# A change to a kernel

A Trainium2 kernel in Tile for eight cores. Each change is traced through the code before it is run; then its result is given, and at the end why.

## The inputs

From the reference program:

~~~python
kernel_name = 'mk_adaln_d1_jaxref_r4_8f7cc7'
_drawn_inputs = setup_float32
def setup_float32(seed: int=0):
    np.random.seed(seed)
    _w = jnp.asarray
    def _L0_attn_setup():
        import jax, jax.numpy as jnp
        import numpy as np
        import math
        DIM = 256
        H = 16
        DK = DIM // H
        SEG = 128
        NN = 2
        DIL = 4
        B, L = (2, 2048)
        def _attn(q, k, v):
            scores = jnp.einsum('bshqd,bshkd->bshqk', q, k) / math.sqrt(q.shape[-1])
            a = jax.nn.softmax(scores, axis=-1)
            return jnp.einsum('bshqk,bshkd->bshqd', a, v)
        key = jax.random.key(0)
        ks = jax.random.split(key, 9)
        scale = 1.0 / math.sqrt(DIM)
        def lin(k):
            return jax.random.normal(k, (DIM, DIM), jnp.float32) * scale
        return {'x': jax.random.normal(ks[0], (B, L, DIM), jnp.float32), 'Wq': lin(ks[1]), 'bq': jnp.zeros((DIM,), jnp.float32), 'Wk': lin(ks[2]), 'bk': jnp.zeros((DIM,), jnp.float32), 'Wv': lin(ks[3]), 'bv': jnp.zeros((DIM,), jnp.float32), 'Wo': lin(ks[4]), 'bo': jnp.zeros((DIM,), jnp.float32)}
    _L0_attn_in = _L0_attn_setup()
    def _L0_ffn_setup():
        import jax, jax.numpy as jnp
        import numpy as np
        B, N, D, E, R, K = (4, 512, 256, 8, 64, 2)
        key = jax.random.key(0)
        ks = jax.random.split(key, 5)
        scale = 0.02
        return {'x': jax.random.normal(ks[0], (B, N, D), dtype=jnp.float32), 'gate_w': jax.random.normal(ks[1], (D, E), dtype=jnp.float32) * scale, 'Wu': jax.random.normal(ks[2], (E, D, R), dtype=jnp.float32) * scale, 'Wv': jax.random.normal(ks[3], (E, D, R), dtype=jnp.float32) * scale, 'Wo': jax.random.normal(ks[4], (E, R, D), dtype=jnp.float32) * scale}
    _L0_ffn_in = _L0_ffn_setup()
    _L0_c = _w((lambda *s: np.random.randn(*s).astype(np.float32) * 0.05)(8, 256))
    _L0_wmod = _w((lambda *s: np.random.randn(*s).astype(np.float32) * 0.05)(256, 6 * 256) * 256 ** (-0.5))
    _d = {'L0_attn_x': _L0_attn_in['x'], 'L0_attn_Wq': _L0_attn_in['Wq'], 'L0_attn_bq': _L0_attn_in['bq'], 'L0_attn_Wk': _L0_attn_in['Wk'], 'L0_attn_bk': _L0_attn_in['bk'], 'L0_attn_Wv': _L0_attn_in['Wv'], 'L0_attn_bv': _L0_attn_in['bv'], 'L0_attn_Wo': _L0_attn_in['Wo'], 'L0_attn_bo': _L0_attn_in['bo'], 'L0_ffn_gate_w': _L0_ffn_in['gate_w'], 'L0_ffn_Wu': _L0_ffn_in['Wu'], 'L0_ffn_Wv': _L0_ffn_in['Wv'], 'L0_ffn_Wo': _L0_ffn_in['Wo'], 'L0_c': _L0_c, 'L0_wmod': _L0_wmod}
    _x0 = _d['L0_attn_x']
    _d['L0_attn_x'] = jax.random.normal(jax.random.fold_in(jax.random.key(0), 1), (8, 2048, 256), dtype=_x0.dtype)
    del _x0
    return _d
def setup_float32(seed=0):
    import zlib
    import numpy as np
    out = dict(_drawn_inputs(seed))
    spreads = {'L0_attn_bq': (0.0, 0.8),
     'L0_attn_bk': (0.0, 0.8),
     'L0_attn_bv': (0.0, 0.1),
     'L0_attn_bo': (0.0, 0.332)}
    factors = {'L0_ffn_gate_w': 8.0, 'L0_ffn_Wu': 8.0, 'L0_ffn_Wv': 8.0, 'L0_ffn_Wo': 8.0}
    for name, (base, spread) in spreads.items():
        noise = np.random.default_rng([zlib.crc32(name.encode()), seed]).standard_normal(out[name].shape)
        drawn = base * np.exp(spread * noise) if base else spread * noise
        out[name] = jnp.asarray(drawn.astype(out[name].dtype))
    for name, factor in factors.items():
        out[name] = (out[name] * factor).astype(out[name].dtype)
    return out
def setup_inputs():
    return {k: jnp.asarray(v).astype(jnp.bfloat16) for k, v in setup_float32(0).items()}
~~~

## The kernel

This version passes the check below.

~~~python
import ml_dtypes
import numpy as np
import concourse.bass as bass
from concourse import mybir
from concourse.libnrt import (
    PhysicalAddress,
    get_dma_mask_from_physical,
    logical_to_physical_core_id,
)
BF = mybir.dt.bfloat16
F32 = mybir.dt.float32
U32 = mybir.dt.uint32
ACT = mybir.ActivationFunctionType
ALU = mybir.AluOpType
AX = mybir.AxisListType
ENG = mybir.EngineType
ALL = ("core_a", "core_b", "hbm")
NSEG, NH, DK = 16, 16, 16
OFFS = (-2, 1, -1, 2)
EPS = 1e-5
CHUNKS = ((0, 4), (4, 4), (8, 4), (12, 1), (13, 3))
BATCH = {39: (0, 1), 57: (2, 3)}
X2B = 3
def input_shard_spec():
    return {
        "L0_attn_x": (ALL, None, None),
        "L0_c": (ALL, None),
    }
def kernel(tc, ins, outs):
    nc = tc.nc
    out = outs[0]
    x_d = ins["L0_attn_x"]
    V, S, G, T = nc.vector, nc.scalar, nc.gpsimd, nc.tensor
    bf = ml_dtypes.bfloat16
    sel_np = np.zeros((8, 4, 128), np.float32)
    for m in range(4):
        for e in range(2):
            sel_np[2 * m + e, m, 64 * e:64 * e + 64] = 1.0
    cst_np = np.zeros((128, 12), np.float32)
    p = np.arange(128)
    cst_np[:, 0] = (p // 16) % 2 == 0
    cst_np[:, 1] = (p // 16) % 2 == 1
    cst_np[:, 2] = EPS
    cst_np[:, 4:12] = np.arange(8)[None, :]
    idn = np.concatenate([np.eye(128), 0.25 * np.eye(128)], axis=1)
    ident_d = nc.inline_tensor(idn.astype(bf), "ident")
    sel_d = nc.inline_tensor(sel_np.astype(bf), "sel")
    cst_d = nc.inline_tensor(cst_np, "cst")
    import contextlib
    with contextlib.ExitStack() as ex:
        cp = ex.enter_context(tc.sbuf_pool(name="const", bufs=1))
        wk = ex.enter_context(tc.sbuf_pool(name="work", bufs=2))
        psS = ex.enter_context(tc.psum_pool(name="psS", bufs=4))
        psO = ex.enter_context(tc.psum_pool(name="psO", bufs=2))
        psM = ex.enter_context(tc.psum_pool(name="psM", bufs=2))
        rp = ex.enter_context(tc.tile_pool(name="rp", bufs=1, space=bass.MemoryType.DRAM))
        dr = ex.enter_context(tc.tile_pool(name="dr", bufs=2, space=bass.MemoryType.DRAM))
        def const(shape, dt, name):
            return cp.tile(shape, dt, name=name)
        x_sb = const([128, NSEG, 256], BF, "x_sb")
        c_col = const([128, 2], BF, "c_col")
        wmod = const([128, 2, 1536], BF, "wmod")
        wq = const([128, 2, 256], BF, "wq")
        wkk = const([128, 2, 256], BF, "wkk")
        wv = const([128, 2, 256], BF, "wv")
        wo = const([128, 2, 256], BF, "wo")
        bcols = const([128, 4, 2], BF, "bcols")
        bo_b = const([128, 256], BF, "bo_b")
        gw = const([128, 2, 8], BF, "gw")
        wu = const([128, 2, 8, 64], BF, "wu")
        wvf = const([128, 2, 8, 64], BF, "wvf")
        wof = const([128, 4, 256], BF, "wof")
        cst = const([128, 12], F32, "cst")
        idt = const([128, 2, 128], BF, "idt")
        sel = const([8, 4, 128], BF, "sel")
        ident, ident4 = idt[:, 0], idt[:, 1]
        mE, mO, epsc = cst[:, 0:1], cst[:, 1:2], cst[:, 2:3]
        iota8 = cst[:, 4:12]
        bq, bk, bv, bo_c = (bcols[:, i] for i in range(4))
        wz = const([128, 256], BF, "wz")
        G.memset(wz[:], 0.0)
        pwz = psM.tile([128, 512], F32, name="pwz", tag="m")
        for _ in range(18):
            T.matmul(pwz[:, 0:256], wz[:, 0:128], wz[:], start=True, stop=True)
        D = nc.sync.dma_start
        wmod_d = ins["L0_wmod"].rearrange("(k p) n -> p k n", p=128)
        def load_x(g):
            D(x_sb[:, g * 4:(g + 1) * 4, :],
              x_d[0, g * 512:(g + 1) * 512, :].rearrange("(t p) c -> p t c", p=128))
        def load_w(t, n):
            D(t[:], ins["L0_attn_" + n].rearrange("(k p) n -> p k n", p=128))
        S.dma_start(c_col[:], ins["L0_c"][0, :].rearrange("(k p) -> p k", p=128))
        S.dma_start(cst[:], cst_d[:])
        load_x(0)
        S.dma_start(wmod[:, :, 0:512], wmod_d[:, :, 0:512])
        D(idt[:], ident_d[:].rearrange("p (i q) -> p i q", i=2))
        S.preload_act_table_set("natural_log_exp_and_others")
        load_w(wkk, "Wk")
        for i, n in enumerate(("bq", "bk")):
            S.dma_start(bcols[:, i], ins["L0_attn_" + n].rearrange("(k p) -> p k", p=128))
        load_w(wq, "Wq")
        load_w(wv, "Wv")
        load_x(1)
        D(wmod[:, :, 512:1024], wmod_d[:, :, 512:1024])
        load_w(wo, "Wo")
        D(wmod[:, :, 1024:1536], wmod_d[:, :, 1024:1536])
        for i, n in enumerate(("bv", "bo")):
            D(bcols[:, 2 + i], ins["L0_attn_" + n].rearrange("(k p) -> p k", p=128))
        D(bo_b[:], ins["L0_attn_bo"][:].partition_broadcast(128))
        D(gw[:], ins["L0_ffn_gate_w"].rearrange("(k p) n -> p k n", p=128))
        D(wof[:], ins["L0_ffn_Wo"].rearrange("(m e) r n -> (e r) m n", e=2))
        load_x(2)
        load_x(3)
        for k in range(2):
            D(wu[:, k], ins["L0_ffn_Wu"][:, k * 128:(k + 1) * 128, :].rearrange("e p r -> p e r"))
            D(wvf[:, k], ins["L0_ffn_Wv"][:, k * 128:(k + 1) * 128, :].rearrange("e p r -> p e r"))
        D(sel[:], sel_d[:])
        kT = const([128, 2, 2048], BF, "kT")
        kd = const([128, 2, 19, 2, 32], BF, "kd")
        qEO = const([128, 2, NSEG, 2, 128], BF, "qEO")
        v_sb = const([128, NSEG, NH, 17], BF, "v_sb")
        VD = const([128, NSEG, 4, NH * 17], BF, "VD")
        xT = const([128, NSEG, 2, 128], BF, "xT")
        VDh = VD.rearrange("p s g (h d) -> p s g h d", d=17)
        V.memset(kd[:, :, 0:3, 0], 0.0)
        V.memset(kd[:, :, 16:19, 1], 0.0)
        V.memset(v_sb[:, :, :, 16:17], 1.0)
        def zero_vd(eng, segs):
            for s in segs:
                eng.memset(VD[:, s], 0.0)
                for s_, g in ((0, 0), (0, 2), (1, 0), (14, 3), (15, 1), (15, 3)):
                    if s_ == s:
                        eng.memset(VDh[32 * g:32 * g + 32, s, g, :, 16:17], 1.0)
        zero_vd(V, range(6))
        ec = const([128, 2], F32, "ec")
        rc = const([128, 2], F32, "rc")
        scf = const([128, 2], F32, "scf")
        schl = const([128, 2, 2], BF, "schl")
        schf = const([128, 2, 2], F32, "schf")
        mod = const([128, 12], F32, "mod")
        ca = const([128, 2], F32, "ca")
        cb = const([128, 2], F32, "cb")
        bqkf = const([128, 2, 2], F32, "bqkf")
        bqf, bkf = bqkf[:, 0], bqkf[:, 1]
        S.activation(ec[:], c_col[:], ACT.Exp, scale=-1.0)
        V.tensor_scalar(ec[:], ec[:], 1.0, None, ALU.add)
        V.reciprocal(rc[:], ec[:])
        V.tensor_tensor(scf[:], c_col[:], rc[:], ALU.mult)
        V.tensor_copy(schl[:, :, 0], scf[:])
        V.tensor_tensor(schl[:, :, 1], scf[:], schl[:, :, 0], ALU.subtract)
        def mod_cols(j0, j1):
            pm = psM.tile([128, 512], F32, name="pm", tag="m")
            for j in range(j0, j1):
                for k in range(2):
                    T.matmul(pm[:, 2 * (j - j0):2 * (j - j0) + 2], wmod[:, k, j * 128:(j + 1) * 128], schl[:, k],
                             start=k == 0, stop=k == 1)
            V.tensor_reduce(mod[:, j0:j1], pm[:, 0:2 * (j1 - j0)].rearrange("p (j i) -> p j i", i=2), AX.X, ALU.add)
        mod_cols(0, 4)
        sa, sb = mod[:, 0:2], mod[:, 6:8]
        V.tensor_scalar(ca[:], mod[:, 2:4], 1.0, None, ALU.add)
        def ln_scale(mv, n, name):
            ln = wk.tile([128, n], F32, name=name + "_ln")
            rs = wk.tile([128, n], F32, name=name + "_rs")
            nm = wk.tile([128, n], F32, name=name + "_nm")
            S.activation(ln[:], mv[:, :, 1], ACT.Ln, bias=epsc)
            S.activation(rs[:], ln[:], ACT.Exp, scale=-0.5)
            V.scalar_tensor_tensor(nm[:], mv[:, :, 0], -1.0, rs[:], ALU.mult, ALU.mult)
            return rs, nm
        def ln_apply(eng, src_of, n, mv, name):
            rs, nm = ln_scale(mv, n, name)
            xh = wk.tile([128, n, 256], BF, name=name + "_xh")
            for t in range(n):
                eng.tensor_scalar(xh[:, t], src_of(t), rs[:, t:t + 1], nm[:, t:t + 1], ALU.mult, ALU.add)
            return xh, rs
        def transpose_mod(xh, hT, ct, n, scale, bias, on_act=False):
            pt = psM.tile([128, n * 128], BF, name="pt", tag="m")
            for t in range(n):
                T.transpose(pt[:, t * 128:(t + 1) * 128], xh[:, t, ct * 128:(ct + 1) * 128], ident)
            if on_act:
                S.activation(hT[:, ct], pt[:], ACT.Identity, bias=bias[:, ct:ct + 1], scale=scale[:, ct:ct + 1])
            else:
                V.tensor_scalar(hT[:, ct], pt[:], scale[:, ct:ct + 1], bias[:, ct:ct + 1], ALU.mult, ALU.add)
        clk = dict(pe=0.0, act=0.0)
        def pe(cols):
            clk["pe"] += cols / 2.1
        def stats1(g):
            st = wk.tile([128, 4, 6], F32, name="st1")
            mv = wk.tile([128, 4, 2], F32, name="mv1")
            for t in range(4):
                V.bn_stats(st[:, t], x_sb[:, g * 4 + t])
                V.bn_aggr(mv[:, t], st[:, t])
            return mv
        def qkv(g):
            first = g == 0
            mv = stats1(g)
            if not first:
                zero_vd(G, range(4 * g + 2, min(4 * g + 6, NSEG)))
                yield 1500
            xh, _ = ln_apply(V if first else G, lambda t: x_sb[:, g * 4 + t], 4, mv, "l1")
            yield 4000
            hT = wk.tile([128, 2, 512], BF, name="l1_hT")
            for ct in range(2):
                transpose_mod(xh, hT, ct, 4, ca, sa, on_act=first and ct == 1)
                pe(512)
                if ct == 1:
                    done.add(("t", g))
                yield 300 + 1500 * ct
            if first:
                V.tensor_copy(bqkf[:], bcols[:, 0:2])
            def k_part(ct):
                cs = slice(ct * 128, ct * 128 + 128)
                pk = psM.tile([128, 512], F32, name="pk", tag="m")
                for k in range(2):
                    T.matmul(pk[:], wkk[:, k, cs], hT[:, k], start=k == 0, stop=k == 1)
                pe(1024)
                sl = slice(g * 512, (g + 1) * 512)
                if first:
                    S.activation(kT[:, ct, sl], pk[:], ACT.Identity, bias=bkf[:, ct:ct + 1])
                else:
                    V.tensor_scalar(kT[:, ct, sl], pk[:], bkf[:, ct:ct + 1], None, ALU.add)
                src = kT[:, ct, sl].rearrange("p (n t) -> p n t", t=128)[:, :, 0:128:4]
                eng = V if first else G
                eng.tensor_copy(kd[:, ct, g * 4:g * 4 + 4, 1], src)
                eng.tensor_copy(kd[:, ct, g * 4 + 3:g * 4 + 7, 0], src)
            def q_part(ct):
                cs = slice(ct * 128, ct * 128 + 128)
                pq = psM.tile([128, 512], F32, name="pq", tag="m")
                for k in range(2):
                    T.matmul(pq[:], wq[:, k, cs], hT[:, k], start=k == 0, stop=k == 1)
                pe(1024)
                qt = wk.tile([128, 4, 128], BF, name="qt")
                V.tensor_scalar(qt[:], pq.rearrange("p (n t) -> p n t", t=128), bqf[:, ct:ct + 1], None, ALU.add)
                eng = V
                eng.tensor_scalar(qEO[:, ct, g * 4:g * 4 + 4, 0], qt[:], mE, None, ALU.mult)
                eng.tensor_scalar(qEO[:, ct, g * 4:g * 4 + 4, 1], qt[:], mO, None, ALU.mult)
            def v_part(t2):
                pv = psM.tile([128, 2, 256], F32, name="pv", tag="m")
                for t in range(2):
                    tt = t2 * 2 + t
                    for k in range(2):
                        T.matmul(pv[:, t], hT[:, k, tt * 128:(tt + 1) * 128], wv[:, k], start=k == 0, stop=k == 1)
                pe(1024)
                s0 = g * 4 + t2 * 2
                S.activation(v_sb[:, s0:s0 + 2, :, 0:16], pv.rearrange("p t (h d) -> p t h d", d=16), ACT.Identity)
                clk["act"] += 478
            k_part(0)
            yield 300
            q_part(0)
            done.add(("half", g))
            yield 300
            if not first:
                k_part(1)
                yield 300
                q_part(1)
                yield 300
            for t2 in range(2):
                v_part(t2)
                yield 300
            for gi, off in enumerate(OFFS):
                n0 = max(g * 4, off)
                n1 = min(g * 4 + 4, NSEG + off)
                (S if first and gi % 2 else nc.sync).dma_start(VD[32 * gi:32 * gi + 32, n0 - off:n1 - off, gi, :],
                                                             v_sb[0:128:4, n0:n1].rearrange("p s h d -> p s (h d)"))
            done.add(("v", g))
            if first:
                yield 0
                k_part(1)
                yield 0
                q_part(1)
            done.add(g)
            yield 300
            for t2 in range(2):
                px = psM.tile([128, 2, 2, 128], BF, name="px", tag="m")
                for t in range(2):
                    for k in range(2):
                        T.transpose(px[:, t, k], x_sb[:, g * 4 + t2 * 2 + t, k * 128:(k + 1) * 128], ident)
                pe(512)
                s0 = g * 4 + t2 * 2
                S.activation(xT[:, s0:s0 + 2], px[:], ACT.Identity)
                clk["act"] += 478
                yield 300
        done = set()
        ones = const([128, 128], BF, "ones")
        onesf = const([128, 128], F32, "onesf")
        scb = const([128, 2, 2, 128], BF, "scb")
        bvb = const([128, 2, 128], BF, "bvb")
        bvf = const([128, 2, 2], F32, "bvf")
        gab = const([128, 512], F32, "gab")
        ga, gb = gab[:, 0:256], gab[:, 256:512]
        wo2 = const([128, 2, 272], BF, "wo2")
        wof2 = const([128, 4, 256], BF, "wof2")
        gbo = const([128, 256], F32, "gbo")
        brow = {nv: const([128, 256], F32, f"brow{nv}") for nv in (2, 3, 4)}
        gwf = const([128, 2, 8], F32, "gwf")
        G0 = const([128, 2, 8], F32, "G0")
        Gc = const([128, 2, 8], F32, "Gc")
        Gx = const([128, 2, 16], BF, "Gx")
        wo2T = const([128, 2, 2, 128], BF, "wo2T")
        WG = const([128, 2, 8], F32, "WG")
        gofs = const([128, 4, 16], F32, "gofs")
        def setup():
            G.memset(ones[:], 1.0)
            G.memset(onesf[:], 1.0)
            G.memset(gofs[:], 0.0)
            V.tensor_copy(schf[:], schl[:])
            for k in range(2):
                for i in range(2):
                    V.tensor_scalar(scb[:, k, i], ones[:], schf[:, k, i:i + 1], None, ALU.mult)
            mod_cols(4, 12)
            V.tensor_scalar(cb[:], mod[:, 8:10], 1.0, None, ALU.add)
            yield 700
            for i, col in enumerate((512, 1280)):
                pg = psM.tile([128, 256], F32, name="pg", tag="m")
                for k in range(2):
                    for hl in range(2):
                        T.matmul(pg[:], scb[:, k, hl], wmod[:, k, col:col + 256],
                                 start=k == 0 and hl == 0, stop=k == 1 and hl == 1)
                g1 = wk.tile([128, 256], F32, name="g1", bufs=1)
                g2 = wk.tile([128, 256], F32, name="g2", bufs=1)
                g3 = wk.tile([128, 256], F32, name="g3", bufs=1)
                V.tensor_copy(g3[:], pg[:])
                G.tensor_scalar(g1[:], g3[:], 0.0, 2.0, ALU.is_ge, ALU.mult)
                V.tensor_scalar(g2[:], g3[:], 0.25, None, ALU.max)
                V.scalar_tensor_tensor(g2[:], g3[:], -1.0, g2[:], ALU.mult, ALU.max)
                V.scalar_tensor_tensor(gab[:, i * 256:i * 256 + 256], g1[:], 1.0, g2[:], ALU.subtract, ALU.mult)
                if i == 0:
                    for k in range(2):
                        V.tensor_tensor(wo2[:, k, 0:256], wo[:, k], ga, ALU.mult)
                    G.tensor_tensor(gbo[:], bo_b[:], ga, ALU.mult)
                else:
                    for m in range(4):
                        G.tensor_tensor(wof2[:, m], wof[:, m], gb, ALU.mult)
                pe(1024)
                yield 700
            V.tensor_copy(bvf[:], bcols[:, 2:4])
            for k in range(2):
                V.tensor_scalar(bvb[:, k], ones[:], bvf[:, 0, k:k + 1], None, ALU.mult)
            pb = psM.tile([128, 256], F32, name="pb", tag="m")
            for k in range(2):
                T.matmul(pb[:], bvb[:, k], wo2[:, k, 0:256], start=k == 0, stop=k == 1)
            for nv in (2, 3, 4):
                V.scalar_tensor_tensor(brow[nv][:], pb[:], 1.0 + 0.25 * nv, gbo[:], ALU.mult, ALU.add)
            yield 700
            G.tensor_copy(gwf[:], gw[:])
            for k in range(2):
                V.tensor_scalar(G0[:, k], gwf[:, k], cb[:, k:k + 1], None, ALU.mult)
            pc = psM.tile([128, 64], F32, name="pc", tag="m")
            for k in range(2):
                T.matmul(pc[:, 0:8], onesf[:], G0[:, k], start=k == 0, stop=k == 1)
            for k in range(2):
                V.scalar_tensor_tensor(Gc[:, k], pc[:, 0:8], -1.0 / 256, G0[:, k], ALU.mult, ALU.add)
            V.tensor_copy(Gx[:, :, 0:8], Gc[:])
            V.tensor_tensor(Gx[:, :, 8:16], Gc[:], Gx[:, :, 0:8], ALU.subtract)
            yield 700
            pw2 = psM.tile([128, 2, 2, 128], BF, name="pw2", tag="m")
            for ka in range(2):
                for ko in range(2):
                    T.transpose(pw2[:, ko, ka], wo2[:, ka, ko * 128:(ko + 1) * 128], ident)
            V.tensor_copy(wo2T[:], pw2[:])
            yield 700
            pwg = psM.tile([128, 2, 16], F32, name="pwg", tag="m")
            for ka in range(2):
                for ko in range(2):
                    T.matmul(pwg[:, ka], wo2T[:, ko, ka], Gx[:, ko], start=ko == 0, stop=ko == 1)
            V.tensor_reduce(WG[:], pwg.rearrange("p k (i e) -> p k e i", i=2), AX.X, ALU.add)
            V.tensor_copy(wo2[:, :, 256:264], WG[:])
            V.tensor_tensor(wo2[:, :, 264:272], WG[:], wo2[:, :, 256:264], ALU.subtract)
            gsg = wk.tile([128, 2], F32, name="gsg", bufs=1)
            gac = wk.tile([128, 2], F32, name="gac", bufs=1)
            V.tensor_scalar(gsg[:], mod[:, 4:6], 0.0, 2.0, ALU.is_ge, ALU.mult)
            V.tensor_scalar(gac[:], mod[:, 4:6], 0.25, None, ALU.max)
            V.scalar_tensor_tensor(gac[:], mod[:, 4:6], -1.0, gac[:], ALU.mult, ALU.max)
            V.scalar_tensor_tensor(gac[:], gsg[:], 1.0, gac[:], ALU.subtract, ALU.mult)
            yield 700
            pbc = psM.tile([128, 64], F32, name="pbc", tag="m")
            for ko in range(2):
                for ka in range(2):
                    T.matmul(pbc[:, ko:ko + 1], wo[:, ka, ko * 128:(ko + 1) * 128], bv[:, ka:ka + 1],
                             start=ka == 0, stop=ka == 1)
            bcol = wk.tile([128, 4, 2], F32, name="bcol", bufs=1)
            for i, nv in enumerate((2, 3, 4)):
                V.scalar_tensor_tensor(bcol[:, i], pbc[:, 0:2], 1.0 + 0.25 * nv, bvf[:, 1], ALU.mult, ALU.add)
            G.tensor_tensor(bcol[:, 0:3], bcol[:, 0:3], gac.unsqueeze(1).to_broadcast([128, 3, 2]), ALU.mult)
            G.tensor_copy(bcol[:, 3], sb)
            bbc = wk.tile([128, 4, 2, 128], F32, name="bbc", bufs=1)
            for i in range(4):
                for k in range(2):
                    V.tensor_scalar(bbc[:, i, k], onesf[:], bcol[:, i, k:k + 1], None, ALU.mult)
            yield 2500
            pgc = psM.tile([128, 64], F32, name="pgc", tag="m")
            for i in range(4):
                for k in range(2):
                    T.matmul(pgc[:, i * 8:i * 8 + 8], bbc[:, i, k], (gwf if i == 3 else Gc)[:, k],
                             start=k == 0, stop=k == 1)
            V.tensor_copy(gofs[:, :, 0:8], pgc[:, 0:32].rearrange("p (i e) -> p i e", e=8))
            done.add("setup")
            yield 700
        def scores(s, ct, rg):
            Sp = psS.tile([128, 2, 256], F32, name="Sp", tag="S")
            rows = slice(32 * rg, 32 * rg + 32)
            q = qEO[rows, ct, s].rearrange("p e t -> p (e t)")
            T.matmul(Sp[:, 0], kT[rows, ct, s * 128:(s + 1) * 128], q, start=True, stop=True)
            T.matmul(Sp[:, 1], kd[rows, ct, s + 1:s + 3].rearrange("p a b t -> p (a b t)"), q,
                     start=True, stop=True)
            return Sp
        def probs(Sp):
            P = wk.tile([128, 2, 2, 128], BF, name="P", bufs=6)
            S.activation(P.rearrange("p c e t -> p (c e t)"), Sp.rearrange("p c t -> p (c t)"), ACT.Exp, scale=0.25)
            return P
        def values(O, s, ct, half, r, P):
            for e in range(2):
                j = 2 * r + e
                h = ct * 8 + half * 4 + j
                T.matmul(O[:, j * 85:j * 85 + 17], P[:, 0, e], v_sb[:, s, h, :], start=True, stop=True)
                T.matmul(O[:, j * 85 + 17:j * 85 + 85], P[:, 1, e],
                         VD[:, s, :, h * 17:(h + 1) * 17], start=True, stop=True)
        def log_z(O):
            lz = wk.tile([128, 20], F32, name="lz", bufs=4)
            S.activation(lz[:], O[:, 0:340].rearrange("p (g d) -> p g d", d=17)[:, :, 16], ACT.Ln)
            return lz
        def normalize(O, lz, ct, half, On):
            rz = wk.tile([128, 20], F32, name="rz", bufs=4)
            S.activation(rz[:], lz[:], ACT.Exp, scale=-1.0)
            h0 = (ct * 8 + half * 4) * 16
            V.tensor_tensor(
                On[:, :, h0:h0 + 64].rearrange("p g (j d) -> p j g d", d=16),
                O[:, 0:340].rearrange("p (j g d) -> p j g d", j=4, d=17)[:, :, :, 0:16],
                rz.rearrange("p (j g) -> p j g", j=4).unsqueeze(3).to_broadcast([128, 4, 5, 16]),
                ALU.mult)
        def seg_post(s, On, ch):
            while "setup" not in done:
                yield 1000
            t = s - ch["s0"]
            nv = sum(0 <= s + o < NSEG for o in OFFS)
            xb = wk.tile([128, 256], F32, name="xb")
            G.tensor_tensor(xb[:], x_sb[:, s], brow[nv][:], ALU.add)
            pa = psM.tile([128, 2, 128], F32, name="pa", tag="m")
            aT = wk.tile([128, 2, 128], BF, name="aT")
            for ct in range(2):
                for gi in range(5):
                    T.matmul(pa[:, ct], On[:, gi, ct * 128:(ct + 1) * 128], ident if gi == 0 else ident4,
                             start=gi == 0, stop=gi == 4)
                pe(640)
                if ct == 0:
                    yield 200
            V.tensor_copy(aT[:], pa[:])
            yield 1500
            py = psM.tile([128, 272], F32, name="py", tag="m")
            for ct in range(2):
                T.matmul(py[:], aT[:, ct], wo2[:, ct], start=ct == 0, stop=False)
            for ct in range(2):
                T.matmul(py[:, 256:272], xT[:, s, ct], Gx[:, ct], start=False, stop=ct == 1)
            V.tensor_tensor(ch["x2"][:, t], py[:, 0:256], xb[:], ALU.add)
            V.tensor_tensor(ch["Lg"][:, t], py[:, 256:272], gofs[:, nv - 2], ALU.add)
            st = wk.tile([128, 6], F32, name="st2")
            V.bn_stats(st[:], ch["x2"][:, t])
            V.bn_aggr(ch["mv"][:, t], st[:])
            pe(600)
            yield 1500
            if t == ch["n"] - 1:
                yield from ffn_pre(ch)
                ch["ready"] = True
        def ffn_pre(ch):
            n, x2, last = ch["n"], ch["x2"], ch["last"]
            E = V if last else G
            yield 1200
            xh, rs = ln_apply(E, lambda t: x2[:, t], n, ch["mv"], "l2")
            Lg = ch["Lg"]
            L = wk.tile([128, n, 8], F32, name="L")
            E.tensor_tensor(L[:], Lg[:, :, 0:8], Lg[:, :, 8:16], ALU.add)
            E.tensor_tensor(L[:], L[:], rs.unsqueeze(2).to_broadcast([128, n, 8]), ALU.mult)
            E.tensor_tensor(L[:], L[:], gofs[:, 3:4, 0:8].to_broadcast([128, n, 8]), ALU.add)
            m8 = wk.tile([128, n, 8], F32, name="m8")
            i8 = wk.tile([128, n, 8], U32, name="i8")
            for t in range(n):
                V.max(m8[:, t], L[:, t])
                V.max_index(i8[:, t], m8[:, t], L[:, t])
            fi = wk.tile([128, n, 2], F32, name="fi")
            V.tensor_copy(fi[:], i8[:, :, 0:2])
            w01 = wk.tile([128, 2, n], F32, name="w01")
            dd = wk.tile([128, n], F32, name="dd")
            V.tensor_tensor(dd[:], m8[:, :, 1], m8[:, :, 0], ALU.subtract)
            if not last:
                yield 1200 + 900 * n
            hT = wk.tile([128, 2, n * 128], BF, name="l2_hT")
            ch["hT"] = hT
            for ct in range(2):
                transpose_mod(xh, hT, ct, n, cb, sb)
                pe(n * 128)
                yield 300
            S.activation(dd[:], dd[:], ACT.Exp)
            V.tensor_scalar(w01[:, 1], dd[:], 1.0, None, ALU.add)
            V.reciprocal(w01[:, 0], w01[:, 1])
            V.tensor_tensor(w01[:, 1], w01[:, 0], dd[:], ALU.mult)
            wsel = wk.tile([128, 2, n, 8], F32, name="wsel")
            for i in range(2):
                V.tensor_tensor(wsel[:, i], iota8.unsqueeze(1).to_broadcast([128, n, 8]),
                                fi[:, :, i:i + 1].to_broadcast([128, n, 8]), ALU.is_equal)
                E.tensor_tensor(wsel[:, i], wsel[:, i],
                                w01[:, i].unsqueeze(2).to_broadcast([128, n, 8]), ALU.mult)
            wg = wk.tile([128, n, 8], BF, name="wg")
            E.tensor_tensor(wg[:], wsel[:, 0], wsel[:, 1], ALU.add)
            if not last:
                yield 2500
            pw = psM.tile([8, n * 128], BF, name="pw", tag="m")
            for t in range(n):
                T.transpose(pw[:, t * 128:(t + 1) * 128], wg[:, t], ident)
            wT = wk.tile([8, n * 128], BF, name="wT")
            ch["wT"] = wT
            V.tensor_copy(wT[:], pw[:])
            if not last:
                wd = dr.tile([8, n * 128], BF, name="wd")
                D(wd[:], wT[:])
                wb = wk.tile([128, 4, n * 128], BF, name="wb")
                ch["wb"] = wb
                for e in range(2):
                    D(wb[e * 64:(e + 1) * 64],
                      wd.rearrange("(m e) t -> e m t", e=2)[e].partition_broadcast(64))
            pe(n * 128)
            yield 300
        def ffn_up(ch):
            n, hT, last = ch["n"], ch["hT"], ch["last"]
            N = n * 128
            sT = wk.tile([128, 4, N], BF, name="sT")
            ch["sT"] = sT
            for m in range(4):
                pu, pv = (psS.tile([128, 512], F32, name=nm, tag="S") for nm in ("pu", "pvf"))
                for pp, w in ((pu, wu), (pv, wvf)):
                    for k in range(2):
                        T.matmul(pp[:, 0:N], w[:, k, 2 * m:2 * m + 2].rearrange("p e r -> p (e r)"), hT[:, k],
                                 start=k == 0, stop=k == 1)
                su = wk.tile([128, N], BF, name="su")
                S.activation(su[:], pu[:, 0:N], ACT.Silu)
                sv = wk.tile([128, N], BF, name="sv", bufs=4)
                V.tensor_tensor(sv[:], pv[:, 0:N], su[:], ALU.mult)
                if last:
                    pwb = psM.tile([128, N], F32, name="pwb", tag="m")
                    T.matmul(pwb[:], sel[:, m], ch["wT"][:], start=True, stop=True)
                    V.tensor_tensor(sT[:, m], sv[:], pwb[:], ALU.mult)
                else:
                    (V if m % 2 else G).tensor_tensor(sT[:, m], sv[:], ch["wb"][:, m], ALU.mult)
                pe(4 * N)
                clk["act"] += 478
        def ffn_down(ch):
            n, x2 = ch["n"], ch["x2"]
            ot = wk.tile([128, n, 256], BF, name="ot")
            for t0 in range(0, n, 2):
                w = min(2, n - t0)
                po = psM.tile([128, 2, 256], F32, name="po", tag="m")
                for t in range(w):
                    for m in range(4):
                        T.matmul(po[:, t], ch["sT"][:, m, (t0 + t) * 128:(t0 + t + 1) * 128], wof2[:, m],
                                 start=m == 0, stop=m == 3)
                    pe(1024)
                    if t == 0 and w == 2:
                        yield 200
                V.tensor_tensor(ot[:, t0:t0 + w], po[:, 0:w], x2[:, t0:t0 + w], ALU.add)
                yield 300
            send(ch, ot)
            yield 300
        def out_view(b0, b1, s0, n):
            return out[b0:b1, s0 * 128:(s0 + n) * 128, :].rearrange("b (t p) c -> p b t c", p=128)
        def send(ch, ot):
            s0, n = ch["s0"], ch["n"]
            rs = cc.sems[ch["i"]]
            rv = ch["recv"]
            for arm in tc.SwitchCoreId([ENG.Pool], n=128):
                r = arm.logical % 8
                me = int(arm) % 128
                root_l = arm.logical - r
                root = logical_to_physical_core_id(root_l, arm.node_id_4, trn_type="TRN2")
                if r == 0:
                    total = 0
                    for q in range(1, 8):
                        src = logical_to_physical_core_id(root_l + q, arm.node_id_4, trn_type="TRN2")
                        total += bin(get_dma_mask_from_physical(src, root)).count("1")
                    cc.wait_inc(rs, total, acquire=[rv[:]])
                    G.dma_start(out_view(0, 1, s0, n), ot[:].unsqueeze(1))
                    G.dma_start(out[1:8, s0 * 128:(s0 + n) * 128, :], rv[1:8])
                else:
                    pa = PhysicalAddress.from_phys(root, node_id=arm.node_id_4)
                    cc.remote_dma(
                        rv[r].rearrange("(t p) c -> p t c", p=128), ot[:],
                        remote_sem=rs, pid=pa.pnc, routing_id=pa.rid,
                        dma_engine_mask=get_dma_mask_from_physical(me, root))
        CH = []
        for i, (s0, n) in enumerate(CHUNKS):
            CH.append(dict(i=i, s0=s0, n=n, last=i == len(CHUNKS) - 1, ready=False,
                           recv=rp.tile([8, n * 128, 256], BF, name=f"recv{i}"),
                           Lg=const([128, n, 16], F32, f"Lg{i}"),
                           mv=const([128, n, 2], F32, f"mv2_{i}")))
        by_seg = {c["s0"] + t: c for c in CH for t in range(c["n"])}
        cc = ex.enter_context(tc.collective(replica_groups=[list(range(8))],
                                            shared_outs=[c["recv"][:] for c in CH], sems=len(CH)))
        cc.wait_entry_barrier(synchronizes=[c["recv"][:] for c in CH])
        ex.enter_context(tc.manual_schedule(engines={ENG.Activation, ENG.PE}))
        tasks = []
        def add(gen, first=False):
            tasks.insert(0 if first else len(tasks), [clk["pe"], gen])
        def step(now=None):
            for tk in list(tasks):
                if now is None or tk[0] <= now:
                    try:
                        d = next(tk[1])
                        tk[0] = clk["pe"] + d
                        return True
                    except StopIteration:
                        tasks.remove(tk)
            return False
        def fill(until):
            while clk["pe"] < until:
                if not step(clk["pe"]):
                    clk["pe"] += 50
        def drain(until=lambda: not tasks):
            for _ in range(2000):
                if until():
                    return
                if not step(clk["pe"]):
                    clk["pe"] += 50
            raise RuntimeError("the task list made no progress")
        def run(gen):
            for _ in gen:
                pass
        q0, q1 = qkv(0), qkv(1)
        next(q0)
        next(q0)
        next(q0)
        next(q1)
        next(q1)
        while ("half", 0) not in done:
            next(q0)
        UNITS = [(s, ct, half) for s in range(NSEG) for ct in range(2) for half in range(2)]
        Sps = {}
        def do_scores(u):
            s, ct, half = UNITS[u]
            if ct == 1 and s == 0:
                drain(lambda: 0 in done)
            if s % 4 == 2 and s < 14:
                drain(lambda: s // 4 + 1 in done)
            Sps[u] = [scores(s, ct, 2 * half + r) for r in range(2)]
            pe(650)
            clk["s"] = clk["pe"]
        do_scores(0)
        clk["act"] = clk["pe"] + 300
        while ("v", 0) not in done:
            next(q0)
        add(q0)
        add(q1)
        add(setup())
        On = {}
        pend = None
        for u, (s, ct, half) in enumerate(UNITS):
            if u == 10:
                drain(lambda: "setup" in done)
            if (ct, half) == (0, 0):
                On[s] = wk.tile([128, 5, 256], BF, name="On", bufs=4)
                if s == by_seg[s]["s0"]:
                    by_seg[s]["x2"] = wk.tile([128, by_seg[s]["n"], 256], F32, name="x2", bufs=X2B)
                if s in (3, 7):
                    add(qkv(s // 4 + 2))
            clk["act"] = max(clk["act"], clk["s"] + 100)
            Pa = probs(Sps[u][0])
            clk["act"] += 478
            a_done = clk["act"]
            if pend is not None:
                ps, pct, ph, pO, pP = pend
                values(pO, ps, pct, ph, 1, pP)
                lz = log_z(pO)
                clk["act"] += 68
            Pc = probs(Sps[u][1])
            clk["act"] += 478
            if pend is not None:
                normalize(pO, lz, pct, ph, On[ps])
                clk["act"] += 110
                if (pct, ph) == (1, 1):
                    add(seg_post(ps, On.pop(ps), by_seg[ps]), first=True)
                    tasks[0][0] += 1500
            if u in BATCH:
                chs = [CH[i] for i in BATCH[u]]
                drain(lambda: all(c["ready"] for c in chs))
                S.preload_act_table_set("silu_and_others")
                clk["act"] = max(clk["act"], clk["pe"]) + 1283
                for c in chs:
                    ffn_up(c)
                S.preload_act_table_set("natural_log_exp_and_others")
                clk["act"] = max(clk["act"], clk["pe"]) + 1283
                for c in chs:
                    add(ffn_down(c), first=True)
                    tasks[0][0] += 3500
            if u + 1 < len(UNITS):
                do_scores(u + 1)
            fill(a_done + 100)
            if u == 0:
                drain(lambda: ("t", 1) in done)
            Ot = psO.tile([128, 512], F32, name="O", tag="O")
            values(Ot, s, ct, half, 0, Pa)
            pe(640)
            pend = (s, ct, half, Ot, Pc)
            fill(clk["act"] + 50)
        ps, pct, ph, pO, pP = pend
        values(pO, ps, pct, ph, 1, pP)
        normalize(pO, log_z(pO), pct, ph, On[ps])
        add(seg_post(ps, On.pop(ps), by_seg[ps]), first=True)
        drain(lambda: CH[-1]["ready"])
        S.preload_act_table_set("silu_and_others")
        ffn_up(CH[-1])
        add(ffn_down(CH[-1]))
        drain()
~~~

## The check

Each version is built for the chip and then run in the instruction-level simulator with its race detector on. The run must end, and the outputs must be finite and agree with the reference within bounds. A version can fail by a data race, a semaphore race, a deadlock, NaN or inf, wrong values, a read of memory that it has not written, or a refusal by the build. The simulator fills memory that was never written with NaN and refuses most reads of bytes that still belong to an earlier tile. Tile gives a tile its slot at its first write; tiles of one tag take their slots in the order in which the code first writes them, while other ready work may be reordered; a deadlock over slots is found when the kernel is built. The race detector takes semaphore waits and drains, with what follows from them, as order. Queue order serves between TensorE's matmuls and transposes, except in the row-tile case below; on another engine it does not order a compute instruction's write after an earlier compute instruction's read, whatever the distance. It also counts as data races, when nothing orders them, two engines on one PSUM bank and 32-partition quadrant, reads included; two matmuls from different row tiles of one tiling mode into one bank and quadrant; and two Pool instructions in which different Q7 cores both read or both write the same 16 partitions, the cores being counted from each operand's start partition. A wait on an engine's compute instruction covers its earlier compute instructions. Most reads of SBUF or PSUM bytes last written under another tensor's name are refused, padding included.

## Change 1, to the kernel above

~~~diff
--- before.py
+++ after.py
@@ -79,9 +79,12 @@
         bq, bk, bv, bo_c = (bcols[:, i] for i in range(4))
         wz = const([128, 256], BF, "wz")
         G.memset(wz[:], 0.0)
-        pwz = psM.tile([128, 512], F32, name="pwz", tag="m")
-        for _ in range(18):
-            T.matmul(pwz[:, 0:256], wz[:, 0:128], wz[:], start=True, stop=True)
+        pwz = psO.tile([128, 512], F32, name="pwz", tag="O")
+        def warm(n, dst=None):
+            d = pwz[:, 0:256] if dst is None else dst
+            for _ in range(n):
+                T.matmul(d, wz[:, 0:128], wz[:, 0:d.shape[-1]], start=True, stop=True)
+        warm(16)
         D = nc.sync.dma_start
         wmod_d = ins["L0_wmod"].rearrange("(k p) n -> p k n", p=128)
         def load_x(g):
@@ -131,7 +134,7 @@
                 for s_, g in ((0, 0), (0, 2), (1, 0), (14, 3), (15, 1), (15, 3)):
                     if s_ == s:
                         eng.memset(VDh[32 * g:32 * g + 32, s, g, :, 16:17], 1.0)
-        zero_vd(V, range(6))
+        zero_vd(G, range(6))
         ec = const([128, 2], F32, "ec")
         rc = const([128, 2], F32, "rc")
         scf = const([128, 2], F32, "scf")
@@ -156,6 +159,7 @@
                              start=k == 0, stop=k == 1)
             V.tensor_reduce(mod[:, j0:j1], pm[:, 0:2 * (j1 - j0)].rearrange("p (j i) -> p j i", i=2), AX.X, ALU.add)
         mod_cols(0, 4)
+        warm(18)
         sa, sb = mod[:, 0:2], mod[:, 6:8]
         V.tensor_scalar(ca[:], mod[:, 2:4], 1.0, None, ALU.add)
         def ln_scale(mv, n, name):
@@ -202,6 +206,8 @@
             for ct in range(2):
                 transpose_mod(xh, hT, ct, 4, ca, sa, on_act=first and ct == 1)
                 pe(512)
+                if first:
+                    warm(5 + 3 * ct)
                 if ct == 1:
                     done.add(("t", g))
                 yield 300 + 1500 * ct
@@ -246,6 +252,8 @@
             k_part(0)
             yield 300
             q_part(0)
+            if first:
+                warm(10)
             done.add(("half", g))
             yield 300
             if not first:
@@ -607,10 +615,11 @@
                     except StopIteration:
                         tasks.remove(tk)
             return False
-        def fill(until):
+        def fill(until, spare):
             while clk["pe"] < until:
                 if not step(clk["pe"]):
-                    clk["pe"] += 50
+                    warm(1, spare)
+                    pe(168)
         def drain(until=lambda: not tasks):
             for _ in range(2000):
                 if until():
@@ -689,14 +698,15 @@
                     tasks[0][0] += 3500
             if u + 1 < len(UNITS):
                 do_scores(u + 1)
-            fill(a_done + 100)
+            spare = (pend[3] if pend is not None else pwz)[:, 344:512]
+            fill(a_done + 100, spare)
             if u == 0:
                 drain(lambda: ("t", 1) in done)
             Ot = psO.tile([128, 512], F32, name="O", tag="O")
             values(Ot, s, ct, half, 0, Pa)
             pe(640)
             pend = (s, ct, half, Ot, Pc)
-            fill(clk["act"] + 50)
+            fill(clk["act"] + 50, Ot[:, 344:512])
         ps, pct, ph, pO, pP = pend
         values(pO, ps, pct, ph, 1, pP)
         normalize(pO, log_z(pO), pct, ph, On[ps])
~~~

### Trace

1. Hunks in order.
- `pwz` moves from psM tag "m" to psO tag "O" (2 slots). `warm(n, dst)` issues zero matmuls, by default into `pwz[:, 0:256]`; the first burst goes from 18 to 16.
- `zero_vd(range(6))` moves from V to G: `VD[:, 0..5]` plus the ones columns.
- `warm(18)` follows `mod_cols(0, 4)`; `warm(5 + 3 * ct)` follows the transposes; `warm(10)` follows `q_part(0)`. All write `pwz`.
- `fill(until, spare)` now issues one matmul into `spare` and adds 80 clock units per idle step, where it added 50.
- The main loop passes `pend[3][:, 344:512]` or `pwz[:, 344:512]`, then `Ot[:, 344:512]`.

2. PSUM room and shapes. The banks are psS 4, psO 2 and psM 2, eight as before. `pwz` is [128,512] F32, one bank, the same size as an O tile. `wz` is [128,256] BF. The default target takes rhs `wz[:, 0:256]`; a spare takes `wz[:, 0:168]` because 512-344=168. K=128, M=128, fp32 output inside one bank: legal. `wz` is written by `G.memset` before any warm is traced. Both calls of `fill` have the new argument.

3. Can `pwz` block the O ring? It takes the first slot at `warm(16)`. The O tile of unit 0 takes the second. The O tile of unit 1 can take the first back if `pwz` has no access traced after that write. The bursts in `qkv(0)` all come by `("half", 0)`, which is reached before the loop. The last possible use is the first `fill` of u=0, where `pend is None`. At u=1 the spare is unit 0's tile. The slot is free in time.

4. Later units. At u the spare is the O tile of u-1, last touched in the first fill of u. Its slot is next wanted at u+1 by `values(Ot, ...)`. Trace order puts the warms before that write, so no O slot waits on a later PE instruction.

5. Do the warms damage sums? With start=True a matmul clears the has_written bits, not the data, over the whole bank and its quadrants, as the Trainium skill's PSUM page states. That would hurt an open group in the bank. `values` writes O only with `start=True, stop=True`, at columns 0..339: j=3 ends at 255+85=340. Nothing accumulates there. Half 0 (columns 0..169) keeps its data when warms write 344..511, and half 1 writes 170..339 afterwards. `pwz` is no longer in a bank used by `mod_cols` or `pt`.

6. Is there a bank conflict between a warm and a reader? In iteration u, `log_z(pO)` reads on ACT and `normalize(pO, ...)` reads on V, then warms write columns 344..511 of that same bank. The columns are disjoint, but bank and quadrants coincide. These are accesses to one tile, and Tile serializes any same-bank pair of two engines within a tensor, so the warm waits for the V read, which itself follows the ACT read through `lz` and `rz`. In the other direction, warms on `Ot` come before `values(pO, ..., 1, ...)` on PE, and `log_z` waits on that later matmul; matmuls complete in program order.

7. Row tiles: the warms use all 128 rows. The K=32 score matmuls write only psS banks. No two row tiles share a bank because of this change.

8. Does the new PE wait close a cycle? The warm waits for `normalize(u-1)`, which needs the `rz` exponential, behind both `probs` of unit u on ACT. Those need `scores(u)`, issued on PE in iteration u-1. The `On` slot of segment s is free at the latest after the pa matmuls of s-4, whose task was added 13 units before. For s=4 that is `seg_post(0)`, freed by `drain(lambda: "setup" in done)` at u=10. Every edge points backwards.

9. `zero_vd` on Pool. For s=0, `VD[:, 0]` is cleared from partition 0, then ones go to partitions 64..95 from start partition 64 (g=2), so different Q7 cores write those bytes. The Pool queue does not order them; the Trainium skill's GPSIMD page says that consecutive Pool instructions are not a barrier between Q7 cores. They overlap within the tile VD, so a WAW dependency is recorded and Tile generates the semaphore. Memsets of other segments touch other bytes. The VD DMAs of g=0 cover s 2..5, 0..2, 1..4 and 0..1, all in range(6) and traced after the clears; the dependency carries over to G.

10. Does the 80-unit step reorder tasks into a slot deadlock? `pa` and `po` hold psM slots across `yield 200`; a third "m" tile written while two are held would hang. Take u=39 as the middle trip. The drain finishes chunk 1's `ffn_pre`, and older tasks appear to finish with it. Let pe=P after ffn_up. Both `ffn_down` tasks are due at P+3500, with act=P+1283. Scores and values reach P+614, and nine idle steps reach P+1334.

11. Continuing: `seg_post(9)` enters in front, due 2834. It writes pa at 2899 (end 3204) and finishes pa at 3814, so pa is released. At 4124 the chunk 1 `ffn_down` opens po, ending 4612, due 4812. At 5227 that task closes po. `seg_post(9)` does py at 6330. Chunk 1 opens its second po at 6921, `seg_post(10)` opens pa at 8024 (two held), then `seg_post(10)` closes it at 8639 and chunk 1 closes at 9249. No third tile appears between. The reason is general: a po step costs 488 and a pa step 305, both above 200, so a holder is due again before a task behind it runs.

12. `x2` has three slots; chunk 3's needs the last read of one of the earlier chunks. Continuing the count, chunk 0's second pair ends near P+15960 at u=52, while `seg_post(12)` is due about P+16660 and writes x2 at least 1700 later. At u=57, chunk 3 has n=1, so its `ffn_down` never holds po across the 200 yield.

13. Could a `seg_post` read `xT` before it is written? `do_scores` at s%4==2 drains `qkv(s // 4 + 1)` up to its done mark, leaving only two px steps before segment 4g arrives eight units later. `seg_post(0)` waits for setup while q0, ahead of it in due time, finishes. The 30-unit shift does not consume that.

14. Weighing: numbers are untouched, because every warm writes zeros to columns nobody reads. The remaining risk is the task interleaving shifted by the step size, which the sampled stretch shows without a hang. The riskiest new access is the warm into `pend[3][:, 344:512]` beside the ACT and V reads of that bank; `spare = (pend[3] if pend is not None else pwz)[:, 344:512]` keeps it inside the same tile, where bank-level dependencies apply. The forecast is a pass.

Verdict before the run: it passes the check (chance of passing: 84 in 100).

### Result

The version deadlocked.

~~~text
concourse.bass_interp.DeadlockException: Deadlock detected!
Tile py_3833 (needed by I-3834, InstMatmult from kernel.py::458) is waiting for a slot of tag 'm' of pool 'psM' (bufs=2); all of that tag's slots are held by pa_3826, po_3810.
If the tiles on a line above must be live at the same time, raise bufs= for their tag or give some of them another tag.
Core 0, ins I-3835, InstMatmult from kernel.py::458 deadlocked waiting for instruction I-3834, InstMatmult from kernel.py::458 to start in instruction I-3835
Core 0, ins I-3836, InstMatmult from kernel.py::460 deadlocked waiting for instruction I-3835, InstMatmult from kernel.py::458 to start in instruction I-3836
Core 0, ins I-3837, InstMatmult from kernel.py::460 deadlocked waiting for instruction I-3835, InstMatmult from kernel.py::458 to start in instruction I-3837
Core 0, ins I-3837, InstMatmult from kernel.py::460 deadlocked waiting for instruction I-3836, InstMatmult from kernel.py::460 to start in instruction I-3837
Core 0, ins I-3838, InstTensorTensor from kernel.py::461 deadlocked waiting for instruction I-3835, InstMatmult from kernel.py::458 to complete in instruction I-3838
Core 0, ins I-3838, InstTensorTensor from kernel.py::461 deadlocked waiting for instruction I-3837, InstMatmult from kernel.py::460 to complete in instruction I-3838
Core 0, ins I-3839, InstTensorTensor from kernel.py::462 deadlocked waiting for instruction I-3835, InstMatmult from kernel.py::458 to complete in instruction I-3839
Core 0, ins I-3839, InstTensorTensor from kernel.py::462 deadlocked waiting for instruction I-3837, InstMatmult from kernel.py::460 to complete in instruction I-3839
Core 0, ins I-3839, InstTensorTensor from kernel.py::462 deadlocked waiting for instruction I-3838, InstTensorTensor from kernel.py::461 to start in instruction I-3839
Core 0, ins I-3841, InstBNStats from kernel.py::464 deadlocked waiting for instruction
~~~

## Trying a fix

`py_3833` finds both psM "m" slots held by `po_3810` and the half-written `pa_3826`. The numbers place this after the loop: four po matmuls (3811-3814), nine numbers for the final `values`, `log_z` and `normalize`, `xb` and its add, `pa_3826`, `aT` and five matmuls (3828-3832), then `py_3833`. So the last `fill` opened po; `seg_post(15)`, added first with no delay, wrote half of pa and yielded 200; `seg_post(14)`, next in the list and due, wrote py ahead of both holders' releasing matmuls. `step` takes the first due task, not a holder. `pe(168)` in `fill` likely moved the clock into this meeting. The message is cut after I-3841. A repair must let no task yield with an "m" tile open: pa and po are the only two places.

~~~diff
--- before.py
+++ after.py
@@ -450,6 +450,4 @@
                              start=gi == 0, stop=gi == 4)
                 pe(640)
-                if ct == 0:
-                    yield 200
             V.tensor_copy(aT[:], pa[:])
             yield 1500
@@ -561,6 +559,4 @@
                                  start=m == 0, stop=m == 3)
                     pe(1024)
-                    if t == 0 and w == 2:
-                        yield 200
                 V.tensor_tensor(ot[:, t0:t0 + w], po[:, 0:w], x2[:, t0:t0 + w], ALU.add)
                 yield 300
~~~

Every pa and po is now opened, filled and followed by its reader in one step, so a new "m" tile no longer waits on pa or po matmuls traced behind it, whatever the clock does. PSUM stays at eight banks and all warms remain. The risk is shifted interleaving: `x2` and `sT` slots need earlier `ffn_down` tasks traced in time, but those now take fewer steps. A fault hidden behind the build deadlock, in the warms or Pool clears, remains possible though less likely. Chance of passing: 84 in 100.

The patched version passed the check.

The run confirms that closing every `pa` and `po` within one step ends the nesting under this schedule; the patched version was not run on a chip. Neither hunk was tested alone. The meeting of `seg_post(15)` and `seg_post(14)` remains a count from numbers, and the blame on `pe(168)` was not isolated. The patch cures the fault for the check and keeps all warms. It gives up the two points where other tasks could enter between the halves. The "must" of the repair is too strict: a task may yield with an "m" tile open as long as no other task can open one while both slots are parked, for instance if the picker resumes a holder first.

## Why change 1 failed

What decides the case is that PE, under `manual_schedule`, keeps the traced order: the work that would free either slot is traced behind the matmul that wants one, and tag "m" has two slots. Tile's first-write slot rule, stated in the check, makes that a build deadlock. Both yields stood in the kernel before the change. There only the timing of the picks kept a third opener out; no line forbade it.

On a chip. The build stops while the instructions are being ordered, so no program exists and nothing reaches a chip.

The trace in hindsight. Step 10 named the right hazard, then step 11 closed it with a false rule: "a holder is due again before a task behind it runs". The code reads `d = next(tk[1])` and then `tk[0] = clk["pe"] + d`, so the 200 is counted after the step's own cost, and a holder is not due when its step ends. Step 11's own figures show it: po ends at 4612 and is due at 4812.

Steps 10 to 12 followed one stretch from unit 39, partly with "appear to finish", and let it stand for the whole run. The end of the kernel was left out: the other `seg_post` tasks get `tasks[0][0] += 1500`, while the last one is added without it and is due at once. At unit 57 step 12 looked only at chunk 3; chunk 2 has four segments, and its `ffn_down`, added in the same batch, does yield with po open. Step 14 then weighed the change by "the sampled stretch". The work on PSUM banks in steps 5 and 6 does not bear on this failure.

To carry over. When a change alters the clock of a hand-written task interleaver, list every yield taken while a pooled tile is unfinished and ask whether as many holders as slots can be parked when another task opens that tag, at the end of the loop too. A sampled timeline does not close this; removing such yields does.
